# A change to a kernel

A Trainium2 kernel in raw Bass. Each change is traced through the code before it is run; then its result is given, and at the end why.

## The inputs

From the reference program:

~~~python
kernel_name = 'mk_vit_tower_d2_tok_img768_r4_fd49d6'
~~~

The reference program's inputs, by name, type and shape:

~~~text
x: float32 [8, 3, 64, 64]
L0_tok_W0: float32 [64, 48]
L0_tok_b0: float32 [64]
L0_tok_W1: float32 [64, 192]
L0_tok_b1: float32 [64]
L0_tok_W2: float32 [64, 768]
L0_tok_b2: float32 [64]
L0_tok_Wf: float32 [192, 192]
L0_tok_bf: float32 [192]
L0_tok_idx0: int32 [4096]
L0_tok_idx1: int32 [1024]
L0_tok_idx2: int32 [256]
L0_attn_w_in: float32 [576, 192]
L0_attn_w_out: float32 [192, 192]
L0_ffn_router_w: float32 [8, 192]
L0_ffn_w1: float32 [8, 192, 768]
L0_ffn_w2: float32 [8, 768, 192]
L1_attn_W_attn: float32 [192, 576]
L1_attn_b_attn: float32 [576]
L1_attn_P_q: float32 [192, 96]
L1_attn_P_k: float32 [192, 96]
L1_attn_P_v: float32 [192, 96]
L1_attn_W_back: float32 [96, 192]
L1_attn_W_proj: float32 [192, 192]
L1_attn_b_proj: float32 [192]
L1_ffn_Wr: float32 [8, 192]
L1_ffn_W1: float32 [8, 768, 192]
L1_ffn_b1: float32 [8, 768]
L1_ffn_W2: float32 [8, 192, 768]
L1_ffn_b2: float32 [8, 192]
L1_ffn_sW1: float32 [768, 192]
L1_ffn_sb1: float32 [768]
L1_ffn_sW2: float32 [192, 768]
L1_ffn_sb2: float32 [192]
~~~

## The kernel

This version passes the check below. Parts that the changes do not touch are left out, as marked.

~~~python
import concourse.bass as bass
import numpy as np
from concourse import mybir
from contextlib import ExitStack
F32 = mybir.dt.float32
BF16 = mybir.dt.bfloat16
F16 = mybir.dt.float16
I32 = mybir.dt.int32
U32 = mybir.dt.uint32
U8 = mybir.dt.uint8
ALU = mybir.AluOpType
ACT = mybir.ActivationFunctionType
AX = mybir.AxisListType
B, CH, IMG = 8, 3, 64
S, D = 256, 192
T = B * S
P = 128
# ... lines 18 to 42 left out
class Core:
    def __init__(self, nc, ctx):
# ... lines 45 to 48 left out
        self.identb = self.sb("identb", [P, P], BF16)
# ... lines 50 to 104 left out
        src, _, out = self.piece(n)
# ... lines 106 to 108 left out
        src, _, out = self.piece(n)
# ... lines 110 to 124 left out
        src, _, out = self.in_turn(i, q)
# ... lines 126 to 177 left out
        before = [m for m in range(n) if self.PLACE[m] == self.PLACE[n]]
# ... lines 179 to 246 left out
def embed(c, a, scratch, out, proj, xnT, vf, views, scale_of, weigher):
# ... lines 248 to 253 left out
    with ExitStack() as s:
# ... lines 255 to 297 left out
        (spread, rooted, normed, xturned, copied, xhigh, xlow, multiplied, taken, peaked, reduced, fixed,
         lifted) = (
            c.sem(f"a0p_{n}") for n in ("spread", "rooted", "normed", "xturned", "copied", "xhigh", "xlow",
                                        "multiplied", "taken", "peaked", "reduced", "fixed", "lifted"))
        put, spaced, warmed = c.sem("a0p_put"), c.sem("a0p_spaced"), c.sem("a0p_warmed")
        consts = ((c.ident[:], "ident"), (w1[:], "W1"), (w2[:], "W2"), (wf[:], "Wf"), (bl[:], "bl"), (w0[:], "W0"),
                  (up[:], "up"), (bias[Z - 1:Z, :], "bf"), (c.identb[:], "identb"), (c.ident16[:], "ident16"))
# ... lines 305 to 318 left out
        with nc.Block(no_gpsimd_drain=True) as block:
            @block.sync
            def _(sp):
# ... lines 322 to 336 left out
                for half in range(2):
                    for m in range(4):
                        sp.wait_ge(taken, 2 * half * EACH + m + 1)
# ... lines 340 to 372 left out
            def _(pe):
# ... lines 374 to 383 left out
                def project(i):
                    pe.wait_ge(xlow, 2 * i + 2)
                    for m in range(EACH):
                        n = i * EACH + m
                        if n >= 4:
                            pe.wait_ge(taken, n - 3)
# ... lines 390 to 499 left out
            def _(act):
# ... lines 501 to 517 left out
                def take(i, m0, m1):
                    for m in range(m0, m1):
                        n = i * EACH + m
                        act.wait_ge(multiplied, n + 1)
                        if m < 4:
                            act.activation(qk_of(i, m), po[0:DC, n % 4, :].rearrange("p (b t) -> p b t", b=4), ACT.Copy,
                                           scale=1.0 / XS).then_inc(taken, 1)
                        else:
                            act.activation(v_of(i, m - 4), pair(po[:, n % 4]), ACT.Copy, scale=1.0 / XS)\
                               .then_inc(taken, 1)
# ... lines 528 to 588 left out
            def _(dve):
# ... lines 590 to 625 left out
                def peaks_of(i, m0, m1):
                    for m in range(m0, m1):
                        dve.wait_ge(taken, i * EACH + m + 1)
# ... lines 629 to 699 left out
def attention0(c, a, scratch, out, proj, pieces, held):
# ... lines 701 to 703 left out
    with ExitStack() as s:
# ... lines 705 to 718 left out
        with ExitStack() as s1:
# ... lines 720 to 757 left out
            with ExitStack() as s2:
# ... lines 759 to 893 left out
                with nc.Block(no_gpsimd_drain=True) as block:
                    @block.tensor
                    def _(pe):
# ... lines 897 to 899 left out
                        for n in range(2):
                            pe.wait_ge(split, n + 1)
                            for k in range(8):
                                t = 8 * n + k
                                last = nc.tensor.transpose(
                                    pr[n][:, k, :], parts[:, t // 2, t % 2].rearrange("p r h -> p (r h)"),
                                    c.identb[:])
# ... lines 907 to 987 left out
            with ExitStack() as s2:
# ... lines 989 to 996 left out
                pc = c.ps("a0_pc", [P, 2, 512], F32, s2)
# ... lines 998 to 1000 left out
                taken = (c.sem("a0c_taken0"), c.sem("a0c_taken1"))
# ... lines 1002 to 1005 left out
                with nc.Block(no_gpsimd_drain=True) as block:
# ... lines 1007 to 1012 left out
                    def _(pe):
# ... lines 1014 to 1027 left out
                        def mix(i, n):
                            j, par = n % 3, n // 6
                            pe.wait_ge(rounded[j], i * 4 + n // 3 + 1)
                            if n % 6 == 0:
                                pe.wait_ge(copied, i * 2 + par + 1)
                                pe.wait_ge(taken[par], i)
                            for k in range(2):
                                h = 2 * (n % 6) + k
                                for qt in range(2):
                                    for kt in range(2):
                                        last = nc.tensor.matmul(
                                            pc[:, par, qt * D + h * HD0:qt * D + (h + 1) * HD0],
# ... lines 1040 to 1072 left out
                    def _(dve):
                        v = nc.vector
                        def take(i, par):
                            for j in range(3):
                                dve.wait_ge(mixed[j], i * 4 + 2 * par + 2)
                            v.tensor_reduce(mxc[:, bass.ds(i * 2 + par, 1)], pc[:, par, 0:2 * D], AX.X, ALU.max,
                                            apply_absolute_value=True).then_inc(measured, 1)
                            v.tensor_copy(ctx0[:, bass.ds(i * 4 + 2 * par, 2), :],
                                          pc[:, par, 0:2 * D].rearrange("p (t d) -> p t d", t=2))\
                             .then_inc(taken[par], 1)
# ... lines 1083 to 1107 left out
                        dve.wait_ge(taken[0], B // 2)
                        dve.wait_ge(taken[1], B // 2)
# ... lines 1110 to 1115 left out
            with ExitStack() as s2:
# ... lines 1117 to 1131 left out
                pb = c.ps("a0_pb", [P, 2, 1024], BF16, s2)
# ... lines 1133 to 1136 left out
                chain, peaked, reduced, rounded, turned, kept, taken, multiplied, ykept, scaled, lifted, summed, \
                    middled, squared, spread, rooted, inverted, raised, rdone, back, added, measured, warmed = (
                    c.sem(f"a0y_{n}") for n in (
                        "chain", "peaked", "reduced", "rounded", "turned", "kept", "taken", "multiplied", "ykept",
# ... lines 1141 to 1143 left out
                with nc.Block(no_gpsimd_drain=True) as block:
# ... lines 1145 to 1154 left out
                    def _(pe):
                        def turn_context(g):
# ... lines 1157 to 1159 left out
                            for k in range(2):
                                for j in range(4):
                                    last = nc.tensor.transpose(
                                        pb[0:DC, g % 2, (4 * k + j) * P:(4 * k + j + 1) * P],
                                        ci[:, 4 * g + j, k * DC:(k + 1) * DC], c.identb[:])
                            last.then_inc(turned, 1)
                        def project(g):
                            if g < 2:
                                pe.wait_ge(kept, g + 1)
                            else:
                                pe.wait_ge(taken, g - 1)
# ... lines 1171 to 1190 left out
                        for g in range(4):
# ... lines 1192 to 1196 left out
                            for j in range(4):
                                for k in range(2):
                                    last = nc.tensor.transpose(
                                        pb[:, g % 2, j * D + k * DC:j * D + (k + 1) * DC],
                                        ri[:, k, (4 * g + j) * P:(4 * g + j + 1) * P], c.identb[0:DC, 0:DC])
                            last.then_inc(back, 1)
                    @block.scalar
                    def _(act):
# ... lines 1205 to 1210 left out
                        for g in range(2):
                            act.wait_ge(turned, g + 1)
                            act.activation(cT[:, :, g * 512:(g + 1) * 512],
                                           pb[0:DC, g, :].rearrange("p (k t) -> p k t", k=2), ACT.Copy)\
# ... lines 1215 to 1246 left out
                    def _(dve):
# ... lines 1248 to 1267 left out
                        for g in range(2, 4):
                            dve.wait_ge(turned, g + 1)
                            v.tensor_copy(cT[:, :, g * 512:(g + 1) * 512],
                                          pb[0:DC, g % 2, :].rearrange("p (k t) -> p k t", k=2)).then_inc(taken, 1)
# ... lines 1272 to 1319 left out
                        for n in range(NT // 2):
# ... lines 1321 to 1323 left out
                            v.scalar_tensor_tensor(c.h[:, pair, :], pb[:, g % 2, j * D:(j + 2) * D]
# ... lines 1325 to 1335 left out
def experts(c, a, scratch, layer, total_d, prepared=None, following=None, back=None, pieces=None):
# ... lines 1337 to 1345 left out
    NV, PARTS = 4, 3
# ... lines 1347 to 2085 left out
        self.py = c.ps("sh_py", [P, 2, 512], F32, ctx)
# ... lines 2087 to 2195 left out
class Halves:
    WIDTH = (2 * FF, FC * D)
    COUNT, FRONT, RAW, PARTS = 2 * E, 7, 4, 3
# ... lines 2199 to 2236 left out
class Folded:
    PARTS = 3
# ... lines 2239 to 2334 left out
def attention1(c, a, scratch, weights, back):
    nc = c.nc
    PARTS = 3
    KS = PARTS * HD1
    VW = PARTS * HD1 + 1
# ... lines 2340 to 2344 left out
    with ExitStack() as s:
        vv = c.sb("a1_vv", [P, NT, H, HD1], F32, s)
        vp = c.sb("a1_vp", [P, NT, H, VW], BF16, s)
        cx = c.sb("a1_cx", [P, NT, H, HD1], F32, s)
        halves = Halves(c, a, scratch, s)
        with ExitStack() as s1:
            qs = c.sb("a1_qs", [P, GROUPS, T], F16, s1)
            ks = c.sb("a1_ks", [P, GROUPS, T], F16, s1)
            with ExitStack() as s2:
# ... lines 2354 to 2372 left out
                with nc.Block(no_gpsimd_drain=True) as block:
# ... lines 2374 to 2382 left out
                    def _(pool):
# ... lines 2384 to 2386 left out
                        pool.memset(vp[:, :, :, VW - 1:VW], 1.0).then_inc(cleared, 1)
# ... lines 2388 to 2534 left out
            with ExitStack() as s2:
# ... lines 2536 to 2558 left out
                with ExitStack() as s3:
# ... lines 2560 to 2570 left out
                    with nc.Block(no_gpsimd_drain=True) as block:
# ... lines 2572 to 2626 left out
                        def _(pe):
                            def score(n):
# ... lines 2629 to 2636 left out
                                                         qs[r0:r0 + KS, g, at0 + qt * P:at0 + (qt + 1) * P],
                                                         ks[r0:r0 + KS, g, at0:at0 + P * (qt + 1)],
                                                         start=(qt == 0), stop=False)
                                for hh in range(4):
                                    last = nc.tensor.matmul(diagonal(pa[:, j, hh]), c.identb[:], both(0),
                                                            start=False, stop=True)
                                last.then_inc(scored, 1)
                            def turn_maxima(part):
                                img0, img1 = SPANS[part]
                                pe.wait_ge(split, part + 1)
                                if part == 0:
                                    pe.wait_ge(read[HOMES[0]], (LAST[0] + 3) // 2 + 1)
                                for k, t in enumerate(range(2 * img0, 2 * img1)):
                                    last = nc.tensor.transpose(
                                        bank(part)[:, k * P:(k + 1) * P],
                                        parts[:, t // 2, t % 2].rearrange("p j r g -> p (j r g)"), c.ident16[:])
                                last.then_inc(turned, 1)
                            for n in range(GROUPS * B):
                                score(n)
                                if n == LAST[0] + 4:
                                    turn_maxima(0)
                            turn_maxima(1)
                        @block.vector
                        def _(dve):
                            v = nc.vector
                            link = Chain(dve, chain).link
                            def maxima(n):
                                j, img, g = n % 2, n // GROUPS, n % GROUPS
                                dve.wait_ge(scored, n + 1)
                                for qt in range(2):
                                    last = v.tensor_reduce(
                                        neg[:, img, qt, 4 * g:4 * g + 4], pa[:, j, :, qt * P:(1 + 2 * qt) * P],
                                        AX.X, ALU.max, negate=True)
                                last.then_inc(read[j], 1)
                            def keep_maxima(part):
                                t0, t1 = (img * S for img in SPANS[part])
                                dve.wait_ge(turned, part + 1)
                                v.tensor_copy(rows[:, t0:t1], bank(part)).then_inc(kept, 1)
                            for n in range(GROUPS * B):
                                maxima(n)
                            dve.wait_ge(split, 1)
                            split_maxima(dve, v, link, 1)
                            keep_maxima(1)
                            dve.wait_ge(kept, 2)
                HG = 3
                LIFT = float(2 ** 15)
                e = c.sb("a1_e", [P, 4, HG, 3 * P], F32, s2)
                hl = c.sb("a1_hl", [P, 4, 2, HG, 3 * P], F16, s2)
                vnow = c.sb("a1_vnow", [P, 2, 2, H, VW], BF16, s2)
                copied = c.sem("a1c_copied")
                vsum = c.sb("a1_vsum", [P, 2, 12, HD1], F32, s2)
                inv = c.sb("a1_inv", [P, 2, 12], F32, s2)
                pb = c.ps("a1_pb", [P, 2, HG, 512], F32, s2)
                pc = c.ps("a1_pc", [P, 2, 512], F32, s2)
                scored, summed, inverted = (c.sem(f"a1c_{n}") for n in ("scored", "summed", "inverted"))
                raised, taken, high = ((c.sem(f"a1c_{n}0"), c.sem(f"a1c_{n}1")) for n in ("raised", "taken", "high"))
                mixed, lowered = ([c.sem(f"a1c_{n}{b}") for b in range(4)] for n in ("mixed", "lowered"))
                turns = B // 2
                with nc.Block(no_gpsimd_drain=True) as block:
                    @block.sync
                    def _(sp):
                        put_rows(sp, 1)
                        take_rows(sp, 1)
                    @block.tensor
                    def _(pe):
                        def score(i, n):
                            j, at0 = n % 2, i * 2 * S + (n // 4) * S
                            if n % 4 == 0 and 2 * i + n // 4 in (0, LATE):
                                pe.wait_ge(sent[0 if i == 0 else 1], 16 * 4)
                            pe.wait_ge(raised[j], i * 4 + n // 2)
                            for kt in range(2):
                                for hh in range(HG):
                                    h = HG * (n % 4) + hh
                                    r0, g = 32 * (h % 4), h // 4
                                    nc.tensor.matmul(pb[:, j, hh, 2 * kt * P:(2 + kt) * P],
                                                     ks[r0:r0 + KS + PARTS, g, at0 + kt * P:at0 + (kt + 1) * P],
                                                     qs[r0:r0 + KS + PARTS, g, at0 + kt * P:at0 + S],
                                                     start=(kt == 0), stop=False)
                            for hh in range(HG):
                                last = nc.tensor.matmul(diagonal(pb[:, j, hh]), c.identb[:], both(1),
                                                        start=False, stop=True)
                            last.then_inc(scored, 1)
                        def mix(i, n):
                            pe.wait_ge(lowered[n % 4], i * 2 + n // 4 + 1)
                            if n % 4 == 0:
                                pe.wait_ge(copied, i * 2 + n // 4 + 1)
                            if n % 2 == 0:
                                pe.wait_ge(taken[n // 2 % 2], i * 2 + n // 4)
                            for hh in range(HG):
                                h = HG * (n % 4) + hh
                                for qt in range(2):
                                    first = (qt * 6 + h % 6) * VW
                                    for kt in range(qt + 1):
                                        blk = qt if kt == 0 else 2
                                        for r in range(2):
                                            last = nc.tensor.matmul(
                                                pc[:, n // 2 % 2, first:first + VW],
                                                hl[:, n % 4, r, hh, blk * P:(blk + 1) * P],
                                                vnow[:, n // 4, kt, h, :],
                                                start=(kt == 0 and r == 0), stop=(kt == qt and r == 1))
                            last.then_inc(mixed[n % 4], 1)
                        def turn(i, ahead):
                            for n in range(8):
                                if n + 2 < ahead:
                                    score(i, n + 2)
                                if n >= 1:
                                    mix(i, n - 1)
                                elif i >= 1:
                                    mix(i - 1, 7)
                        score(0, 0)
                        score(0, 1)
                        for i in range(turns - 1):
                            turn(i, 10)
                        turn(turns - 1, 8)
                        mix(turns - 1, 7)
                    @block.scalar
                    def _(act):
                        def turn(i):
                            for n in range(8):
                                j = n % 2
                                act.wait_ge(scored, i * 8 + n + 1)
                                act.wait_ge(lowered[n % 4], i * 2 + n // 4)
                                act.activation(e[:, n % 4], pb[:, j, :, 0:3 * P], ACT.Exp, scale=sscale).then_inc(raised[j], 1)
                                if n % 4:
                                    act.wait_ge(raised[j], i * 4 + n // 2 + 1)
                                    act.wait_ge(mixed[n % 4], i * 2 + n // 4)
                                    act.activation(hl[:, n % 4, 0], e[:, n % 4], ACT.Copy, scale=LIFT)\
                                       .then_inc(high[1], 1)
                        turn(0)
                        for i in range(1, turns):
                            turn(i)
                    @block.vector
                    def _(dve):
                        v = nc.vector
                        def split_high(i, n):
                            dve.wait_ge(raised[0], i * 4 + n // 2 + 1)
                            dve.wait_ge(mixed[n % 4], i * 2 + n // 4)
                            v.tensor_scalar(hl[:, n % 4, 0], e[:, n % 4], LIFT, None, ALU.mult).then_inc(high[0], 1)
                        def split_low(i, n):
                            if n % 4:
                                dve.wait_ge(high[1], i * 6 + 3 * (n // 4) + n % 4)
                            else:
                                dve.wait_ge(high[0], i * 2 + n // 4 + 1)
                            v.scalar_tensor_tensor(hl[:, n % 4, 1], e[:, n % 4], LIFT, hl[:, n % 4, 0],
                                                   ALU.mult, ALU.subtract).then_inc(lowered[n % 4], 1)
                        def take(i, m):
                            j = m % 2
                            for b in range(2):
                                dve.wait_ge(mixed[2 * j + b], i * 2 + m // 2 + 1)
                            src = pc[:, j, 0:12 * VW].rearrange("p (t d) -> p t d", t=12)
                            v.tensor_reduce(vsum[:, j],
                                            src[:, :, 0:VW - 1].rearrange("p t (r d) -> p t d r", r=PARTS),
                                            AX.X, ALU.add).then_inc(summed, 1)
                            v.reciprocal(inv[:, j], src[:, :, VW - 1]).then_inc(inverted, 1)
                            dve.wait_ge(summed, i * 4 + m + 1)
                            dve.wait_ge(inverted, i * 4 + m + 1)
                            out = cx[:, bass.ds(i * 4 + 2 * (m // 2), 2), 6 * j:6 * j + 6, :]
                            v.tensor_tensor(out, vsum[:, j].rearrange("p (t h) d -> p t h d", t=2),
                                            inv[:, j].rearrange("p (t h) -> p t h", t=2).unsqueeze(3)
                                            .to_broadcast([P, 2, 6, HD1]), ALU.mult).then_inc(taken[j], 1)
                        def turn(i):
                            for img in range(2):
                                v.tensor_copy(vnow[:, img], vp[:, bass.ds(i * 4 + 2 * img, 2), :, :])\
                                 .then_inc(copied, 1)
                            for n in range(8):
                                if n % 4 == 0:
                                    split_high(i, n)
                                split_low(i, n)
                                if n % 2 == 1 and n > 2:
                                    take(i, n // 2 - 1)
                            take(i, 3)
                        turn(0)
                        for i in range(1, turns):
                            turn(i)
                        dve.wait_ge(taken[0], 2 * turns)
                        dve.wait_ge(taken[1], 2 * turns)
        with ExitStack() as s1:
            cT = c.sb("a1_cT", [DK + 1, T], F32, s1)
            pt = c.ps("a1_ptt", [P, 4, 512], F32, s1)
            py = c.ps("a1_py", [P, 4, 512], F32, s1)
            turned, kept, multiplied, added, oneset, measured = (
                c.sem(f"a1o_{n}") for n in ("turned", "kept", "multiplied", "added", "oneset", "measured"))
            c.retire()
            with nc.Block(no_gpsimd_drain=True) as block:
                @block.tensor
                def _(pe):
                    for g in range(4):
                        for j in range(4):
                            t = 4 * g + j
                            last = nc.tensor.transpose(pt[0:DK, g, j * P:(j + 1) * P],
                                                       cx[:, t].rearrange("p h d -> p (h d)"), c.ident[:])
                        last.then_inc(turned, 1)
# ... lines 2829 to 2882 left out
def layout(i):
    bfloat16 = np.dtype("bfloat16")
# ... lines 2885 to 2901 left out
    f["identb"] = np.eye(P, dtype=bfloat16)
# ... lines 2903 to 2965 left out
~~~

## The check

Each version is built for the chip and then run in the instruction-level simulator with its race detector on. The run must end, and the outputs must be finite and agree with the reference within bounds. A version can fail by a data race, a semaphore race, a deadlock, NaN or inf, wrong values, a read of memory that it has not written, or a refusal by the build. The simulator fills memory that was never written with NaN and refuses most reads of bytes that still belong to an earlier tile.

## Change 1, to the kernel above

~~~diff
--- before.py
+++ after.py
@@ -2717,11 +2717,14 @@
                                                         start=False, stop=True)
                             last.then_inc(scored, 1)
                         def mix(i, n):
+                            if n % 2 == 0:
+                                pe.wait_ge(taken[n // 2 % 2], i * 2 + n // 4)
+                            for _ in range(8):
+                                nc.tensor.matmul(pc[:, n // 2 % 2, 12 * VW:12 * VW + P], c.identb[:], c.identb[:],
+                                                 start=True, stop=True)
                             pe.wait_ge(lowered[n % 4], i * 2 + n // 4 + 1)
                             if n % 4 == 0:
                                 pe.wait_ge(copied, i * 2 + n // 4 + 1)
-                            if n % 2 == 0:
-                                pe.wait_ge(taken[n // 2 % 2], i * 2 + n // 4)
                             for hh in range(HG):
                                 h = HG * (n % 4) + hh
                                 for qt in range(2):
~~~

### Trace

1. Single hunk, in `mix(i, n)` on the tensor queue. The even-n wait on `taken[n // 2 % 2]` moves from third place to first. Eight matmuls are added at every n, with `c.identb` as both operands, `start=True, stop=True`, writing `pc[:, n // 2 % 2, 12 * VW:12 * VW + P]`, with no increment. The `lowered` and `copied` waits now follow them. PSUM touched: the two banks of `pc`. No semaphore count changes.

2. Does the output stay inside one bank? `VW = PARTS * HD1 + 1` with PARTS = 3; the HD1 definition is left out. Bound: h reaches 3 * 3 + 2 = 11, so H is at least 12, and `cT` has DK + 1 partitions, where the transpose gives `pt[0:DK]` all H * HD1 columns of `cx`. So 12 * HD1 + 1 <= 128 and HD1 <= 10. Then VW <= 31, 12 * VW <= 372, and the end is at most column 500 of 512. One fp32 bank holds it.

3. Operand legality: `identb` is [P, P] BF16 in SBUF, stationary 128 columns, moving 128 columns, output [128, 128] in F32 PSUM. `score` already streams against `c.identb[:]` as its stationary operand in this same block, ahead of every mix, so its bytes are loaded. Names `VW`, `P` and `c` are in scope; the loop variable `_` is local to `mix` and hides nothing that it calls.

4. Do the dummies damage sums? The Trainium skill's PSUM page says a `start` matmul clears the written bits of the whole bank over the written quadrants, not the data. That would hurt only a group still open in the bank. In `mix`, each (h, qt) group runs over kt and r consecutively, starting at `kt == 0 and r == 0` and stopping at `kt == qt and r == 1`. At mix(0, 1), the groups of mix(0, 0) in bank 0 are all closed; their values stay. The next group starts with its own `start=True`. No bit left by a dummy is relied on.

5. Columns: real groups write `first = (qt * 6 + h % 6) * VW`, largest end 12 * VW. Dummies begin exactly there. `take` reads `pc[:, j, 0:12 * VW]`, so dummy values are never read.

6. Bank conflict with the vector engine, even n. mix(0, 0) and mix(0, 2) wait for `taken` at 0: no take has occurred. mix(0, 4) waits `taken[0]` >= 1, given by take(0, 0). mix(1, 0) waits `taken[0]` >= 2, from take(0, 2); mix(1, 2) waits `taken[1]` >= 2, from takes 1 and 3. Last: mix(3, 6) waits `taken[1]` >= 7, six from turns 0 to 2 plus take(3, 1). The increment sits on the multiply, issued after `summed` and `inverted` waits, so both reads of `pc` are finished. The moved wait stands before the dummies.

7. Odd n has no `taken` wait. Could a take be reading bank 0 during the dummies of mix(0, 1)? take(0, 0) needs `mixed[0]` >= 1 and `mixed[1]` >= 1, and `mixed[1]` rises only on the last matmul of mix(0, 1), after its dummies. Matmuls complete in program order. The same holds for mix(0, 3) with `mixed[3]` and mix(0, 5) with `mixed[1]` >= 2. The preceding even call drained the older take.

8. First trip: the dummies of mix(0, 0) now run without waiting for `lowered[0]`. Could the previous block's tiles in these bytes still be read? The last printed vector work is all maxima, then `keep_maxima(1)` and `dve.wait_ge(kept, 2)`, which finishes reads of `pa` and both maxima banks before that block ends. The Block exit itself is not printed as code, but score(0, 0) and score(0, 1) already write six `pb` banks with waits at zero before this point, besides `sent`. On the same queue the dummies follow those.

9. Deadlock: does the wait order matter? Both orders demand the same values before the real matmuls. mix(0, 4) needs take(0, 0), issued by the vector queue after split_low(0, 3); that needs scores 0 to 3, and score(0, 3) and beyond precede mix(0, 4) in `turn`. take(0, 0) needs only mixes 0 and 1. No cycle arises.

10. At the end, the dummies of mix(3, 7) precede its `mixed[3]` increment, and the vector queue waits `taken[1]` >= 8, so nothing trails into `pt` and `py`. `identb` is only read.

11. No fault was found. The riskiest access is the dummy write into a bank that `take` reads; the moved `pe.wait_ge(taken[n // 2 % 2], i * 2 + n // 4)` closes it for even n and the `mixed` waits in `take` for odd n. The forecast is a pass.

Verdict before the run: it passes the check (chance of passing: 95 in 100).

### Result

The version passed the check. It also gave the right result on a Trainium2 chip.

## Why change 1 passed

A near version failed with a data race:

~~~text
PsumBankConflict: PSUM bank conflict (core 0): Activation READ(a1_pb) and the earlier PE WRITE(a1_pb) both use PSUM bank 0, partitions 0-31, and nothing orders them: the earlier instruction is PE instruction #3936 and engine Activation is only synchronized with PE instructions through #3929.
Prior Instruction I-8746 :  PE Matmult out=[dt.float32@a1_pb_set+384:[[3072, 128], [1, 128]]] in=[dt.bfloat16@identb_set:[[128, 128], [1, 128]], dt.bfloat16@identb_set:[[128, 128], [1, 128]]] start_tensor_calc=True stop_tensor_calc=True tile_size=(128, 128) tile_position=(0, 0) 
[cut]
~~~

From that version to this one:

~~~diff
--- before.py
+++ after.py
@@ -2718,9 +2718,12 @@
                             last.then_inc(scored, 1)
                         def mix(i, n):
+                            if n % 2 == 0:
+                                pe.wait_ge(taken[n // 2 % 2], i * 2 + n // 4)
+                            for _ in range(8):
+                                nc.tensor.matmul(pc[:, n // 2 % 2, 12 * VW:12 * VW + P], c.identb[:], c.identb[:],
+                                                 start=True, stop=True)
                             pe.wait_ge(lowered[n % 4], i * 2 + n // 4 + 1)
                             if n % 4 == 0:
                                 pe.wait_ge(copied, i * 2 + n // 4 + 1)
-                            if n % 2 == 0:
-                                pe.wait_ge(taken[n // 2 % 2], i * 2 + n // 4)
                             for hh in range(HG):
                                 h = HG * (n % 4) + hh
@@ -2740,13 +2743,8 @@
                                 if n + 2 < ahead:
                                     score(i, n + 2)
-                                hold(n % 2)
                                 if n >= 1:
                                     mix(i, n - 1)
                                 elif i >= 1:
                                     mix(i - 1, 7)
-                        def hold(j):
-                            for r in range(8):
-                                nc.tensor.matmul(pb[:, j, r % HG, 3 * P:4 * P], c.identb[:], c.identb[:],
-                                                 start=True, stop=True)
                         score(0, 0)
                         score(0, 1)
~~~

The riskiest place is a dummy write into a `pc` bank that `take` may still be reading. For even n, `pe.wait_ge(taken[n // 2 % 2], i * 2 + n // 4)` now stands before the eight dummies. For odd n, `take` cannot begin on that bank until `dve.wait_ge(mixed[2 * j + b], i * 2 + m // 2 + 1)` sees the increment on the last real matmul of that odd call, and its dummies precede that matmul. The Trainium skill's TensorE page states that matmuls complete in program order. Columns do not matter here: the skill's PSUM page has engines collide by bank and quadrant.

The near version shows the loss of such an order. `hold(n % 2)` ran just after `score(i, n + 2)`, which has the same parity and had already put `.then_inc(scored, 1)` on its last matmul. Activation could then read `pb[:, j, :, 0:3 * P]` while `hold` wrote `3 * P:4 * P` of the same banks. The message names `a1_pb` at +384 with `identb` for both inputs, bank 0: a write with j = 0 and `r % HG` = 0. PE #3936 lies seven past #3929. If #3929 carries the increment and the eight dummies follow directly, it is r = 6, which is likely. This version removes `hold`, and its dummies write only `pc`.

The trace in hindsight. The forecast was right. Steps 6 and 7 decided it. Their counts recompute: `mix(0, 4)` needs 1, `mix(1, 0)` and `mix(1, 2)` need 2, `mix(3, 6)` needs 7 (six plus one), and the final wait is 8. In step 2, 12 * HD1 + 1 <= 128 gives HD1 <= 10, VW <= 31, 372 and 500. Step 8 rests on the unprinted end of the earlier Block, and step 2 bounds HD1 from `cT` instead of reading its definition. The passing check settles both for the simulator, and the correct chip result agrees.

To carry over. When filler matmuls are added to a PSUM bank that another engine reads, place them after the wait that frees the bank and before the matmul whose increment releases the reader; unused columns of the same bank give no protection.
